# A change to a kernel

A Trainium2 kernel in raw Bass. Each change is traced through the code before it is run; then its result is given, and at the end why.

## The inputs

From the reference program:

~~~python
kernel_name = 'mk_gnn_preln_d2_gnn_r8_d3d61d'
~~~

The reference program's inputs, by name, type and shape:

~~~text
x: float32 [1250, 1024]
src: int32 [20000]
dst: int32 [20000]
edge_weight: float32 [20000]
L0_gnn_wenc: float32 [500, 1024]
L0_gnn_benc: float32 [500]
L0_gnn_wdec: float32 [1024, 500]
L0_gnn_bdec: float32 [1024]
L0_gnn_conv_weight: float32 [500, 500]
L0_gnn_lin_weight: float32 [500, 500]
L1_gnn_W: float32 [1024, 1024]
L1_gnn_b: float32 [1024]
~~~

## The kernel

This version passes the check below. Parts that the changes do not touch are left out, as marked.

~~~python
from contextlib import ExitStack
import concourse.bass as bass
from concourse import mybir
ALU = mybir.AluOpType
ACT = mybir.ActivationFunctionType
AX = mybir.AxisListType.X
F32 = mybir.dt.float32
F32R = mybir.dt.float32r
F16 = mybir.dt.float16
BF16 = mybir.dt.bfloat16
I32 = mybir.dt.int32
U32 = mybir.dt.uint32
NODES, D, F, EDGES = 1250, 1024, 500, 20000
P = 128
T = 10
KD = D // P
KF = 4
FP = KF * P
B = 2 * P
NB = 5
S = 500
NS = 3
W = 25
NW = NODES // W
WS = S // W
WC = W * T
SUB = 5
SD = W // SUB
KC = SD * T
ROWS = NODES // SD
EP = 125
RG = ROWS // EP
ALIGN = 16
ROW = 128
HC = EDGES // ALIGN // EP
CH = EDGES // EP
RING = 3
UNITS = 4
STG = 4
XBANKS = 6
LATE = 2
XRING = 6
WPARTS = 3
LAG = 2
SIGS = 4
FIRST = 6
AHEAD = 2
OPEN = 4.0
PAIR = 2
HSCALE = 1024.0
MAGIC = 12582912.0
EPS = 1e-5
KEY, SLO, W1, W2, W3 = range(5)
NODESP = P * T
HK = KD // 2
LEFTS = 4
ZCOLS = 2 * P * NB
PRODUCTS = (
# ... lines 59 to 66 left out
NP = len(PRODUCTS)
FINAL = {out: p for p, (_, _, out) in enumerate(PRODUCTS)}
CHAIN = {p: max([q for q in range(p) if PRODUCTS[q][1] == PRODUCTS[p][1]], default=None) for p in range(NP)}
LEFT_SUMS = {2: ((0, 0), (1, 0), (0, 0)), 4: ((0, 1), (0, 1), (0, 0)), 5: ((0, 0), (1, 1), (0, 0))}
RIGHTS = (
    (3, (0, 1), (0, 0)),
    (2, (1, 1), "before"),
    (6, (1, 0), "before"),
    (5, (1, 1), (0, 1)),
    (4, (1, 1), None),
    (0, (1, 0), None),
    (1, (0, 0), None),
)
NK = len(RIGHTS) - 2
RIGHT_AT = ((1, 2), (1, 13), (13, 14), (24, 24), (None, 25), (None, 34), (None, 36))
TRADES = ((0, 2), (1, None), (2, 3), (None, 4), (3, None), (4, 5), (None, 6))
def tile_rows(t):
    return min(P, NODES - P * t)
def feat_rows(f):
    return min(P, F - P * f)
def block_cols(b):
    return min(B, NODES - B * b)
def agg_cols(n):
    return min(S, NODES - S * n)
def schedule():
    def turn(b):
        return [("t", b, q) for q in range(KD // 2)]
    def statistics(b):
        return [("stats", 2 * b), ("stats", 2 * b + 1), ("var", 2 * b, 2 * b + 2), ("scale", 2 * b, 2 * b + 2)]
    def norms(b):
        return [("norm", 2 * b), ("norm", 2 * b + 1)]
    def encoder(b):
        return [("e", b, f) for f in range(KF)]
    def mix(*lists):
        return [s for _, _, s in sorted(((j + 0.5) / len(l), i, s) for i, l in enumerate(lists) for j, s in enumerate(l))]
    cut_we = [("cut", "we", k) for k in range(KD)]
    cut_wc = [("cut", "wc", k) for k in range(KF)]
    cut_wl = [("cut", "wl", k) for k in range(KF)]
    opening = [("swl", 0, f) for f in range(KF)]
    t0 = turn(0)
    lo = [("lo", *s) for s in t0]
    steps = statistics(0)[:3] + [("starts",), ("idents",)] + statistics(0)[3:] + norms(0) + statistics(1)[:3] + cut_we[:1]
    steps += t0[:1] + statistics(1)[3:] + cut_we[1:2] + t0[1:2] + lo[:2] + cut_we[2:3] + t0[2:] + cut_we[3:4] + lo[2:]
    steps += cut_we[4:6] + norms(1)[:1] + cut_we[6:] + norms(1)[1:] + [("parts",)]
    dense = encoder(0)[:PAIR] + [("fields",)] + turn(1) + statistics(2) + norms(2) + encoder(0)[PAIR:] + [("edges",)]
    for b in range(1, NB):
        e = encoder(b)
        dense += e[:1] + (turn(b + 1) if b + 1 < NB else [])
        if b == NB - 2:
            dense += [("load", "wc")]
        if b + 2 < NB:
            dense += mix(e[1:], statistics(b + 2) + norms(b + 2))
        elif b + 1 < NB:
            dense += e[1:]
        else:
            dense += e[1:2] + mix(e[2:], cut_wc)
    dense += [("load", "wl")] + [("g", t) for t in range(4)] + mix(cut_wl, [("g", t) for t in range(4, T)]) + opening[:2]
    def due(w):
        return w + OPEN * (NW - w) / NW
    stream = [(0, ("hot", 0)), (0, ("hot", 1))]
    for w in range(NW):
        stream += [(due(w), ("win", w))]
        if w == WS + STG:
            stream += [(due(w), ("raw", 0))]
        if w + 2 < NW:
            stream += [(due(w), ("hot", w + 2))]
    begin = dense.index(("edges",)) + 1
    total, spent, late = sum(s[0] in ("e", "g", "swl") for s in dense[begin:]), 0, []
    for i, s in enumerate(dense + [("end",)]):
        while stream and i >= begin and (stream[0][0] * total <= spent * NW or s[0] == "end"):
            if stream[0][1] == ("hot", 0):
                steps += [("lo", *g) for g in late]
                late = []
            steps += [stream.pop(0)[1]]
            if len(late) > LAG:
                steps += [("lo", *late.pop(0))]
        if s[0] != "end":
            steps += [s]
            if i >= begin:
                spent += s[0] in ("e", "g", "swl")
        if s[0] in ("e", "g", "t", "edges"):
            late += [s]
        if len(late) > LAG:
            steps += [("lo", *late.pop(0))]
    steps += [("lo", *g) for g in late]
    steps += [("general",)]
    for n in range(NS):
# ... lines 154 to 201 left out
def build(nc, x, edge_rows, heads_dst, nat_src, nat_dst, nat_w,
          wenc, benc, wdec, wconv, wlin, w1, b1, out):
    adj = nc.dram_tensor("adj_scratch", (P, NW, WC), F32).ap()
    rest = nc.dram_tensor("rest_scratch", (P, T, NODES), F16).ap()
    kept = nc.dram_tensor("right_scratch", (NK, P, 2, HK, D // 2), F32).ap()
    STEPS = schedule()
    banks_of, before_in_bank, accs, frees, his, last, turns = {}, {}, {}, {}, {}, {}, {}
    def bank_for(g, first, n):
        i = turns.get((first, n), 0)
        turns[first, n] = i + 1
        banks_of[g] = first + i % n
        before_in_bank[g] = last.get(banks_of[g])
        last[banks_of[g]] = g
    dense = (0, XBANKS)
    for s in STEPS:
        if s[0] == "p":
            dense = (0, 8)
        if s[0] == "swl":
            bank_for(("s", s[1], s[2]), *dense)
        elif s[0] in ("t", "e", "g", "z", "bias", "edges"):
            bank_for(s, *dense)
        elif s[0] == "o":
            if CHAIN[s[1]] is None:
                bank_for(s, *dense)
            else:
                banks_of[s] = banks_of["o", CHAIN[s[1]], s[2]]
                last[banks_of[s]] = s
        elif s[0] == "p":
            for i in range(2):
                bank_for((*s, i), *dense)
        if s[0] in ("t", "e", "g", "z", "bias", "s", "p", "o", "edges"):
            parts = {"s": KF, "p": 2}.get(s[0])
            for g in [s] if parts is None else [(*s, i) for i in range(parts)]:
                accs[g] = len(accs)
                if s[0] != "z":
# ... lines 237 to 244 left out
    with ExitStack() as ctx:
        base = (nc.sbuf_base + 31) // 32 * 32
        def at(name, shape, dt, off):
            n = 1
            for s in shape[1:]:
                n *= s
            assert base + off + n * (2 if dt in (F16, BF16) else 4) <= nc.sbuf_usable_end, name
            return nc.alloc_sbuf_tensor_at(name, shape, dt, offset=base + off)
        def sem(name):
            return ctx.enter_context(nc.semaphore(name))
        top = [0]
        def small(name, shape, dt):
            n = 1
            for s in shape[1:]:
                n *= s
            off = top[0]
            top[0] += (n * (2 if dt in (F16, BF16) else 4) + 31) // 32 * 32
            return at(name, shape, dt, off)
# ... lines 263 to 298 left out
        R_HT = (top[0] + 31) // 32 * 32
        R_C = R_HT + 40000
        R_H0T = R_HT + 4 * KD * ZCOLS + 4 * 8192 + 1024
        R_STG = R_H0T + 32768
        R_RAW = R_STG + 4000 + SIGS * B * 4
        R_G = R_RAW + 20000
        R_OX = R_G + 40960
        R_X = R_OX + (RING * SUB * (256 + 8 * KC) + 31) // 32 * 32
        R_END = R_X + 4 * 4096
        assert R_C + 32768 <= R_H0T and base + R_END <= nc.sbuf_usable_end, (base + R_END, nc.sbuf_usable_end)
        hT = [at(f"hT{i}", [P, KF, NODES], F32R, R_HT + 20000 * i) for i in range(2)]
        cnt = at("cnt", [P, T, NODESP], F16, R_C)
        h0T = [[at(f"h0T{b}{i}", [P, KD, B], F32R, R_H0T + 16384 * b + 8192 * i) for i in range(2)] for b in range(2)]
# ... lines 312 to 316 left out
        h0 = [at(f"h0_{i}", [P, D], F32, R_X + 4096 * i if i < 4 else R_G + 32768 + 4096 * (i - 4)) for i in range(XRING)]
        edges = at("edges", [EP, RG, 3, ROW], I32, R_RAW)
        er = [at(f"er{i}", [EP, RG, ROW], F32, R_RAW + 3072 + 1024 * i) for i in range(5)]
        fld = at("fld", [EP, 5, RG, ROW], BF16, R_RAW + 3072 + 1024 * 5)
        heads_i = at("heads_i", [EP, HC], I32, R_RAW + 10752)
        heads = at("heads", [EP, HC], F32, R_RAW + 10880)
        firsts = at("firsts", [EP, ROWS], F16, R_RAW + 11008)
        before = at("before", [EP, HC, ROWS], F16, R_C)
        wc = [at(f"wc{i}", [P, KF, F], F32R, R_X + 8000 * i) for i in range(2)]
        g_ = [at(f"g{i}", [P, T, F], F32R, R_G + 20000 * i) for i in range(2)]
# ... lines 327 to 333 left out
        rest16 = [at(f"rest16_{i}", [P, WC], F16, R_STG + 2016 + 512 * i) for i in range(2)]
        raw = at("raw", [P, WS, T, W], F32, R_RAW)
        a2 = at("a2", [P, T, NODESP], F16, R_OX)
        st = hT
        wd = [at("wd_hi", [P, KF, D], F32R, R_C + 16384), at("wd_lo", [P, KF, D], F32R, R_C)]
        x1_at = [4096 * i for i in range(4)] + [R_RAW - R_H0T + 3616 + 4096 * i for i in range(4)] + [R_RAW - R_H0T - 480, 16384]
        x1 = [at(f"x1_{t}", [P, D], F32, R_H0T + o) for t, o in enumerate(x1_at)]
        relu1 = at("relu1", [P, 2, D], F32, R_H0T + 20480)
        b1_bc = at("b1_bc", [P, D], F32, R_H0T + 29696)
        bt = at("bt", [P, D], F32, R_H0T + 33792)
        assert R_H0T + 58368 <= R_G
        h1 = [at("h1_hi", [P, T, D], F16, R_G), at("h1_lo", [P, T, D], F16, R_G + 20480)]
        zs = at("zs", [P, KD, ZCOLS], F32, R_HT)
        right_at = R_HT + 4 * KD * ZCOLS
        both = [at(f"right{i}", [P, 2, HK, D // 2], F32R, right_at + 16384 * i) for i in range(2)]
        right = [[both[i][:, j, :, :] for j in range(2)] for i in range(2)]
        second, whole = [[at(f"{n}{i}", [P, HK, D // 2], F32, right_at + 16384 * i + 8192 * j) for i in range(2)]
                        for j, n in enumerate(("second", "whole"))]
        left_at = R_H0T + 20480
        left = [at(f"left{j}", [P, LEFTS, HK, P], F32R, left_at + 2048 * LEFTS * j) for j in range(2)]
        assert right_at + 32768 <= R_H0T and left_at + 4096 * LEFTS <= R_RAW - 480
        cut_of = {
            "we": (at("we_raw", [P, KD, F], F32, R_G + 16000), we),
            "wc": (at("wc_raw", [P, KF, F], F32, R_X + 8000), wc),
            "wl": (at("wl_raw", [P, KF, F], F32, R_H0T + 8000), wl),
            "wd": (at("wd_raw", [P, KF, D], F32, R_C), wd),
        }
        bank = [ctx.enter_context(nc.psum_tensor(f"bank{i}", [128, 512], F32)) for i in range(8)]
        wbank = bank[XBANKS:]
        heads_in = sem("heads_in")
        before_ready = sem("before_ready")
        rows_in = sem("rows_in")
        benc_in = sem("benc_in")
        b1_in = sem("b1_in")
        x_in = [sem(f"x_in{t}") for t in range(T)]
        cut_in = {n: sem(f"{n}_in") for n in ("wc", "wl", "wd")}
        we_in = [sem(f"we_in{i}") for i in range(2)]
        w1_in = [sem(f"w1_in{i}") for i in range(len(RIGHTS))]
        kept_out = [sem(f"kept_out{i}") for i in range(NK)]
        kept_in = {p: sem(f"kept_in{p}") for p in range(2, NP)}
        zs_ready = sem("zs_ready")
        pad_ready = sem("pad_ready")
        summed = sem("summed")
        left_hi = sem("left_hi")
        left_ready = sem("left_ready")
        mixed = sem("mixed")
        right_hi = sem("right_hi")
        right_ready = sem("right_ready")
        raw_in = [sem(f"raw_in{n}") for n in range(NS)]
        raw_again = sem("raw_again")
        xb_in = [sem(f"xb_in{t}") for t in range(T)]
        stage_out = [sem(f"stage_out{i}") for i in range(STG)]
        out_done = sem("out_done")
        iotas = sem("iotas")
        idents = sem("idents")
        vec = sem("vec")
        blank = sem("blank")
        loops_in = sem("loops_in")
        flipped = sem("flipped")
        starts_acc = sem("starts_acc")
        starts_ready = sem("starts_ready")
# ... lines 395 to 403 left out
        stage_ready = sem("stage_ready")
        bias_rows = sem("bias_rows")
        dis_ready = sem("dis_ready")
        acc_ready = sem("acc_ready")
# ... lines 408 to 443 left out
        def acc_done(eng, g):
            eng.wait_ge(acc_ready, accs[g] + 1)
        def hi_done(eng, g):
            eng.wait_ge(hi_ready, his[g] + 1)
        def read_done(eng, g):
            if g[0] == "z":
                eng.wait_ge(zs_ready, KD * g[1] + g[2] + 1)
            else:
                eng.wait_ge(bank_free, frees[g] + 1)
        def cut_done(eng, name, k):
            eng.wait_ge(cut_ready[name], k + 1)
        def cut_lo(eng, ops, s):
            raw_w, parts = cut_of[s[1]]
            eng.wait_ge(cut_hi, cuts[s] + 1)
            ops.tensor_tensor(parts[1][:, s[2], :], raw_w[:, s[2], :], parts[0][:, s[2], :].bitcast(F32),
                              ALU.subtract).then_inc(cut_ready[s[1]], 1)
        def loaded(eng, name, k):
            eng.wait_ge(we_in[k * 2 // KD] if name == "we" else cut_in[name], 16)
        def side(b, place):
            t, h = place
            return zs[:, HK * h:HK * (h + 1), P * (2 * b + t):P * (2 * b + t + 1)]
        def slot_of(i):
            return (i + 1) % 2
        def left_free(eng, p, b):
            i = nth[p, b] - LEFTS
            if i >= 0:
                acc_done(eng, ("o", i // NB, i % NB))
        @block.sync
        def _(sp):
            def rows(a, t):
                return a[P * t:P * t + tile_rows(t), :]
            def load_raw(n, done):
                sp.dma_start(raw[:, 0:agg_cols(n) // W, :, :].rearrange("p w s d -> p w (s d)"),
                             adj[:, WS * n:WS * n + agg_cols(n) // W, :]).then_inc(done, 16)
            sp.dma_start(heads_i[:], heads_dst).then_inc(heads_in, 16)
            for t in range(XRING):
                sp.dma_start(h0[t][0:tile_rows(t), :], rows(x, t)).then_inc(x_in[t], 16)
# ... lines 481 to 485 left out
            for s in STEPS:
# ... lines 487 to 514 left out
                elif s[:2] == ("load", "w1"):
                    def fourth(h):
                        return w1[512 * h[0]:512 * (h[0] + 1), 512 * h[1]:512 * (h[1] + 1)].rearrange("(k p) f -> p k f", p=P)
                    def bring(i):
                        _, first, minus = RIGHTS[i]
                        sp.dma_start(whole[slot_of(i)][:], fourth(first)).then_inc(w1_in[i], 16)
                        if minus and minus != "before":
                            sp.dma_start(second[slot_of(i)][:], fourth(minus)).then_inc(w1_in[i], 16)
                    acc_done(sp, ("p", T - 1, 1))
                    for i in range(2):
# ... lines 525 to 571 left out
                            if b:
                                sp.wait_ge(rest_used, b)
                            sp.dma_start(a2_rest[:, :, 0:block_cols(b)], rest[:, :, B * b:B * b + block_cols(b)]).then_inc(rest_in, 16)
                            sp.wait_ge(rest_in, 16 * (b + 1))
                    sp.wait_ge(stage_ready, NW)
                elif s[0] == "o":
                    p, b = s[1:]
                    t, i = PRODUCTS[p][2]
                    if FINAL[t, i] == p:
                        half = slice(512 * i, 512 * (i + 1))
                        read_done(sp, s)
                        sp.dma_start(rows(out, 2 * b + t)[:, half], x1[2 * b + t][0:tile_rows(2 * b + t), half]).then_inc(out_done, 16)
            sp.wait_ge(out_done, 16 * 2 * T)
        @block.gpsimd
        def _(pool):
            def iota(o, pattern, first, step):
                nc.gpsimd.iota(o, pattern, base=first, channel_multiplier=step,
                               allow_small_or_imprecise_dtypes=True).then_inc(iotas, 1)
            iota(lane[:], [[1, 128]], 0, 0)
            iota(pcol[:], [[0, 1]], 0, 1)
            iota(firsts[:], [[SD, ROWS]], 0, 0)
            nc.gpsimd.memset(mv[:], 1.0).then_inc(iotas, 1)
            iota(wbase[:], [[-SD * EP, RG]], 0, -SD)
            iota(iota_s[:], [[1, 128]], 0, 0)
            iota(iota_k[:], [[1, WC]], 1, 0)
            nc.gpsimd.memset(epsc[:], EPS).then_inc(iotas, 1)
            nc.gpsimd.memset(ones[:], 1.0).then_inc(iotas, 1)
            nc.gpsimd.memset(ones16[:], 1.0).then_inc(iotas, 1)
            nc.gpsimd.memset(minus_half[:], -0.5).then_inc(iotas, 1)
            pool.wait_ge(iotas, 11)
            nc.gpsimd.memset(hT[0][96:128, KF - 1, :].bitcast(F32), 1.0).then_inc(bias_rows, 1)
            nc.gpsimd.memset(hT[1][96:128, KF - 1, :].bitcast(F32), 0.0).then_inc(bias_rows, 1)
            pool.wait_ge(bias_rows, 2)
            for s in STEPS:
                if s[0] == "starts":
                    pool.wait_ge(starts_ready, 1)
                    for j in range(RG):
                        nc.gpsimd.indirect_dma_start(edges[:, j, :, :].rearrange("p f e -> p (f e)"), None, edge_rows,
                                                     bass.IndirectOffsetOnAxis(ap=start[:, j:j + 1], axis=0)).then_inc(rows_in, 16)
                    nc.gpsimd.memset(cnt[:, :, NODES:NODESP], 0.0).then_inc(blank, 1)
                elif s[0] == "var":
                    t0, t1 = s[1:]
                    pool.wait_ge(var_ready, t0 // 2 + 1)
                    nc.gpsimd.tensor_tensor(std[:, t0:t1], dis[:, t0:t1], minus_half[:, 0:t1 - t0], ALU.pow).then_inc(power_ready, 1)
                elif s[0] == "general":
                    pool.wait_ge(missed_ready, 1)
                    m = pool.value_load(missed[0:1, 0:1], min_val=0, max_val=1)
                    with pool.If(m != 0):
                        pool.wait_ge(stage_ready, NW)
                        nc.gpsimd.memset(dacc[:], 0.0).then_inc(gen_deg, 1)
                        with pool.Fori(0, NW) as w:
                            pool.wait_ge(gen_deg, w + 1)
                            pool.wait_ge(gen_stage, 3 * w + 3)
                            nc.gpsimd.tensor_tensor(dacc[:], dacc[:], stage[:, 1, :], ALU.add).then_inc(gen_deg, 1)
                        pool.wait_ge(gen_deg, NW + 1)
                    pool.wait_ge(stage_ready, NW)
                elif s == ("load", "w1"):
                    acc_done(pool, ("p", T - 1, 1))
                    nc.gpsimd.memset(zs[:, :, NODES:ZCOLS], 0.0).then_inc(pad_ready, 1)
                elif s[0] == "z" and s[2] == 0:
                    b = s[1]
                    m = pool.value_load(missed[0:1, 0:1], min_val=0, max_val=1)
                    with pool.If(m != 0):
                        acc_done(pool, ("z", b - 1, KD - 1) if b else ("bias",))
                        nc.gpsimd.dma_start(a2_rest[:, :, 0:block_cols(b)], rest[:, :, B * b:B * b + block_cols(b)]).then_inc(rest_again, 16)
                        pool.wait_ge(rest_again, 16 * (b + 1))
                    pool.wait_ge(stage_ready, NW)
                elif s[0] == "share":
                    t = s[1]
                    n = tile_rows(t)
                    pool.wait_ge(bt_ready, t + 1)
                    pool.wait_ge(h1_ready, T)
                    nc.gpsimd.tensor_tensor(x1[t][0:n, :], x1[t][0:n, :], bt[0:n, :], ALU.add).then_inc(xo_ready, 1)
        @block.scalar
        def _(act):
            act.wait_ge(iotas, 11)
            nc.scalar.activation(csum[:, 0:1], epsc[:], ACT.Sigmoid)
            for s in STEPS:
# ... lines 650 to 663 left out
                elif s[0] == "cut":
                    raw_w, parts = cut_of[s[1]]
                    loaded(act, s[1], s[2])
                    nc.scalar.copy(parts[0][:, s[2], :], raw_w[:, s[2], :]).then_inc(cut_hi, 1)
                elif s[0] == "t":
                    b, q = s[1:]
# ... lines 670 to 675 left out
                elif s[0] == "e":
# ... lines 677 to 682 left out
                    if b == 0:
                        act.wait_ge(bias_rows, 2)
                    nc.scalar.activation(hT[0][0:m, f, B * b:B * b + n], bank[banks_of[s]][0:m, 0:n], ACT.Sigmoid,
                                         bias=benc_c[0:m, f:f + 1])
                    nc.scalar.activation(sig[0:m, i, 0:n], bank[banks_of[s]][0:m, 0:n], ACT.Sigmoid,
                                         bias=benc_c[0:m, f:f + 1]).then_inc(sig_ready, 1)
                elif s[0] == "g":
# ... lines 690 to 692 left out
                    nc.scalar.copy(g_[0][0:n, t, :], bank[banks_of[s]][0:n, 0:F]).then_inc(hi_ready, 1)
                elif s[0] == "parts":
                    act.wait_ge(rows_in, 16 * RG)
                    sf, df, a = [e[:] for e in er[0:3]]
                    nc.scalar.copy(fld[:, W1, :, :], edges[:, :, 2, :].bitcast(F32))
                    nc.scalar.activation(a, edges[:, :, 0, :], ACT.Copy, bias=-(P - 1) / (2.0 * P), scale=1.0 / P)
                    nc.scalar.copy(df, edges[:, :, 1, :])
                    nc.scalar.copy(sf, edges[:, :, 0, :]).then_inc(parts_ready, 1)
                elif s[0] == "edges":
                    act.wait_ge(cap_acc, 1)
                    for o, i, c in ((kkey[:], 0, 0), (skey[:], 0, ROWS), (wq[:, :, 0, :], 1, 0), (wq[:, :, 1, :], 1, ROWS)):
# ... lines 704 to 796 left out
                    nc.scalar.activation(bt[0:n, :], b1_bc[0:n, :], ACT.Copy, scale=cb[0:n, t:t + 1]).then_inc(bt_ready, 1)
        @block.vector
        def _(dve):
            chain = [0]
            v = nc.vector
            def link(ins):
                chain[0] += 1
                ins.then_inc(vec, 1)
                dve.wait_ge(vec, chain[0])
            def divide(o, tmp, a, n):
                link(v.tensor_scalar(tmp, a, 1.0 / n, -(n - 1) / (2.0 * n), ALU.mult, ALU.add))
                link(v.tensor_scalar(o, tmp, MAGIC, MAGIC, ALU.add, ALU.subtract))
            def statistics(t, src, n, rows):
                for i in range(2):
                    if n > 1 and i == 0:
                        dve.wait_ge(mv_ready, n - 1)
                    ins = v.bn_stats(stats[0:rows, t % 2, i, :], src[:, 512 * i:512 * (i + 1)])
                link(ins)
                v.bn_aggr(mv[0:rows, t, :], stats[0:rows, t % 2, :, :].rearrange("p a b -> p (a b)")).then_inc(mv_ready, 1)
            def norm1(t):
                n = tile_rows(t)
                dve.wait_ge(mv_ready, T + t + 1)
                dve.wait_ge(std_ready, t + 1)
                r, m = rstd[0:n, t:t + 1], nbias[0:n, t:t + 1]
                link(v.reciprocal(r, std[0:n, t:t + 1]))
                link(v.tensor_tensor(r, r, dis_s[0:n, t:t + 1], ALU.mult))
                v.scalar_tensor_tensor(m, mv[0:n, t, 0:1], -1.0, r, ALU.mult, ALU.mult).then_inc(rstd_ready, 1)
            dve.wait_ge(iotas, 2)
            v.tensor_scalar(ident[:], lane[:], pcol[:], None, ALU.is_equal).then_inc(idents, 1)
            dve.wait_ge(iotas, 4)
            dve.wait_ge(heads_in, 16)
            link(v.tensor_copy(heads[:], heads_i[:]))
            for c in range(HC):
                ins = v.tensor_scalar(before[:, c, :], firsts[:], heads[:, c:c + 1], None, ALU.is_gt)
            ins.then_inc(before_ready, 1)
            for s in STEPS:
                if s[0] == "stats":
                    t = s[1]
                    n = tile_rows(t)
                    dve.wait_ge(x_in[t], 16)
                    statistics(t, h0[t % XRING][0:n, :], t, n)
                elif s[0] == "starts":
                    dve.wait_ge(starts_acc, 1)
                    link(v.tensor_scalar(start_f[:], wbank[1][0:EP, 2 * ROWS + 2:2 * ROWS + 2 + RG], -1.0, 0.0, ALU.add, ALU.max))
                    v.tensor_copy(start[:], start_f[:]).then_inc(starts_ready, 1)
                elif s[0] == "idents":
                    dve.wait_ge(iotas, 11)
                    v.tensor_scalar(ident16[:], lane[:], pcol[:], None, ALU.is_equal)
                    v.tensor_scalar(identb[:], lane[:], pcol[:], None, ALU.is_equal).then_inc(idents, 1)
                elif s[0] == "var":
                    t0, t1 = s[1:]
                    dve.wait_ge(iotas, 11)
                    dve.wait_ge(mv_ready, t1)
                    v.tensor_scalar(dis[:, t0:t1], mv[:, t0:t1, 1], EPS, None, ALU.add).then_inc(var_ready, 1)
                elif s[0] == "scale":
                    t0, t1 = s[1:]
                    y, q, var = std[:, t0:t1], dsq[:, t0:t1], dis[:, t0:t1]
                    dve.wait_ge(power_ready, t0 // 2 + 1)
                    link(v.scalar_tensor_tensor(q, y, -0.5, y, ALU.mult, ALU.mult))
                    link(v.tensor_tensor(q, q, var, ALU.mult))
                    link(v.scalar_tensor_tensor(rstd[:, t0:t1], q, 1.5, y, ALU.add, ALU.mult))
                    v.scalar_tensor_tensor(nbias[:, t0:t1], mv[:, t0:t1, 0], -1.0, rstd[:, t0:t1], ALU.mult, ALU.mult).then_inc(rstd_ready, 1)
                elif s[0] == "cut":
                    cut_lo(dve, v, s)
                elif s[0] == "fields":
                    dve.wait_ge(parts_ready, 1)
                    wt = edges[:, :, 2, :].bitcast(F32)
                    sf, df, a, b, r = [e[:] for e in er]
                    f = [fld[:, i, :, :] for i in range(5)]
                    v.tensor_tensor(r, wt, f[W1], ALU.subtract)
                    link(v.tensor_scalar(b, a, MAGIC, MAGIC, ALU.add, ALU.subtract))
                    v.tensor_copy(f[W2], r)
                    link(v.tensor_tensor(df, df, wbase[:].unsqueeze(2).broadcast_to([EP, RG, ROW]), ALU.add))
                    v.tensor_tensor(f[W3], r, f[W2], ALU.subtract)
                    v.scalar_tensor_tensor(f[SLO], b, -float(P), sf, ALU.mult, ALU.add)
                    link(v.tensor_scalar(a, df, 0.0, None, ALU.is_ge))
                    link(v.scalar_tensor_tensor(sf, df, float(SD), a, ALU.is_lt, ALU.mult))
                    v.tensor_reduce(cap[:], sf.rearrange("p g e -> p (g e)"), AX, ALU.add)
                    link(v.scalar_tensor_tensor(a, b, float(SD), df, ALU.mult, ALU.add))
                    v.scalar_tensor_tensor(f[KEY], a, 1.0, sf, ALU.add, ALU.mult).then_inc(fields_ready, 1)
                elif s == ("lo", "edges"):
                    s = s[1:]
                    acc_done(dve, s)
# ... lines 880 to 882 left out
                elif s[0] == "hot":
# ... lines 884 to 897 left out
                    v.tensor_tensor(o_key[:, r, :, 1:, :].rearrange("p w n (c i) -> p w n c i", i=2), key.unsqueeze(2).broadcast_to(shape),
                                    wq[:, ws, :, :].unsqueeze(3).broadcast_to(shape), ALU.mult).then_inc(pair_ready, 1)
                elif s[:2] == ("lo", "t"):
                    s = s[1:]
                    b, q = s[1:]
                    n = block_cols(b)
                    hi_done(dve, s)
                    v.tensor_tensor(h0T[b % 2][1][:, 2 * q:2 * q + 2, 0:n],
                                    bank[banks_of[s]][:, 0:2 * B].rearrange("p (k n) -> p k n", k=2)[:, :, 0:n],
                                    h0T[b % 2][0][:, 2 * q:2 * q + 2, 0:n].bitcast(F32), ALU.subtract).then_inc(bank_free, 1)
                elif s[:2] == ("lo", "e"):
                    b, f = s[2:]
                    m, n = feat_rows(f), block_cols(b)
                    dve.wait_ge(sig_ready, b * KF + f + 1)
                    v.tensor_tensor(hT[1][0:m, f, B * b:B * b + n], sig[0:m, (b * KF + f) % SIGS, 0:n],
                                    hT[0][0:m, f, B * b:B * b + n].bitcast(F32), ALU.subtract).then_inc(bank_free, 1)
                elif s[:2] == ("lo", "g"):
                    s = s[1:]
                    t = s[1]
# ... lines 917 to 927 left out
                        def glink(ins):
                            n[0] += 1
                            ins.then_inc(gen_fields, 1)
                            dve.wait_ge(gen_fields, n[0])
# ... lines 932 to 945 left out
                        def keyed(m_, rel, hi_, width):
                            v.tensor_scalar(a, rel, 0.0, None, ALU.is_ge).then_inc(gen_fields, 1)
                            dve.wait_ge(gen_fields, m_ + 1)
                            v.scalar_tensor_tensor(a, rel, float(width), a, ALU.is_lt, ALU.mult).then_inc(gen_fields, 1)
                            dve.wait_ge(gen_fields, m_ + 2)
                            v.scalar_tensor_tensor(d_, hi_, float(width), rel, ALU.mult, ALU.add).then_inc(gen_fields, 1)
                            dve.wait_ge(gen_fields, m_ + 3)
                            v.scalar_tensor_tensor(key, d_, 1.0, a, ALU.add, ALU.mult).then_inc(gen_fields, 1)
# ... lines 954 to 1019 left out
                elif s[0] == "degrees":
# ... lines 1021 to 1030 left out
                    link(v.tensor_scalar(dis_s[:], dis[:], HSCALE, None, ALU.mult))
                    link(v.tensor_copy(dis16[:, :, 0], dis_s[:]))
                    v.tensor_tensor(dis16[:, :, 1], dis_s[:], dis16[:, :, 0], ALU.subtract).then_inc(dis_ready, 1)
                    dve.wait_ge(dis_ready, 1)
# ... lines 1035 to 1043 left out
                elif s[0] == "stats1":
                    t = s[1]
                    read_done(dve, ("p", t, 1))
                    statistics(t, x1[t][0:tile_rows(t), :], T + t, tile_rows(t))
                elif s[0] == "norm1":
                    norm1(s[1])
# ... lines 1050 to 1072 left out
                elif s[0] == "mix":
                    i, k = s[1:]
                    if RIGHTS[i][2] == "before":
                        dve.wait_ge(w1_in[i], 16)
                        if (i - 1, k) in mixes:
                            dve.wait_ge(mixed, mixes[i - 1, k])
                        minus = whole[slot_of(i - 1)]
                    else:
                        dve.wait_ge(w1_in[i], 32)
                        minus = second[slot_of(i)]
                    v.tensor_tensor(whole[slot_of(i)][:, k, :], whole[slot_of(i)][:, k, :], minus[:, k, :],
                                    ALU.subtract).then_inc(mixed, 1)
# ... lines 1085 to 1091 left out
                elif s[0] == "right":
                    i, k = s[1:]
                    dve.wait_ge(right_hi, HK * i + k + 1)
                    if i + 1 < len(RIGHTS) and RIGHTS[i + 1][2] == "before":
                        dve.wait_ge(mixed, mixes[i + 1, k])
                    v.tensor_tensor(right[slot_of(i)][1][:, k, :], whole[slot_of(i)][:, k, :],
# ... lines 1098 to 1110 left out
        def _(pe):
            def take(g):
                if before_in_bank[g] is not None:
                    read_done(pe, before_in_bank[g])
                elif banks_of[g] >= XBANKS:
                    pe.wait_ge(stage_ready, NW)
                return bank[banks_of[g]]
            def product(o, lhs, rhs, first, last):
                pe.matmul(o, lhs[0], rhs[0], start=first, stop=False, skip_group_check=True)
                pe.matmul(o, lhs[0], rhs[1], start=False, stop=False, skip_group_check=True)
                return pe.matmul(o, lhs[1], rhs[0], start=False, stop=last, skip_group_check=True)
            def layer1_z(o, b, f, tiles, parts):
                c = block_cols(b)
                for k in tiles:
                    n = tile_rows(k)
                    pe.wait_ge(h1_ready, k + 1)
                    pe.wait_ge(flipped, 16 * T)
                    for part in parts:
                        if part:
                            pe.wait_ge(rest_again, 16 * (b + 1))
                        moving = a2_rest[0:n, k, 0:c] if part else a2[0:n, k, B * b:B * b + c]
                        for i in range(2):
                            ins = pe.matmul(o, h1[i][0:n, k, 128 * f:128 * (f + 1)], moving,
                                            start=(k == 0 and part == 0 and i == 0),
                                            stop=(k == T - 1 and part == parts[-1] and i == 1),
                                            skip_group_check=True)
                return ins
            def layer1(parts):
                for s in STEPS[STEPS.index(("layer1",)) + 1:]:
                    if s[0] == "bias":
# ... lines 1141 to 1143 left out
                        for k in range(T):
                            n = tile_rows(k)
                            for t in range(T):
                                ins = pe.matmul(o[0:tile_rows(t), 2 * t:2 * t + 2], a2[0:n, k, P * t:P * t + tile_rows(t)],
                                                dis16[0:n, k, :], start=(k == 0 and t == 0), stop=(k == T - 1 and len(parts) == 1),
                                                skip_group_check=True)
                        if len(parts) > 1:
                            for b in range(NB):
                                pe.wait_ge(rest_in, 16 * (b + 1))
# ... lines 1153 to 1161 left out
                    elif s[0] == "z":
                        b, f = s[1:]
                        c = block_cols(b)
                        if b == 0 and f < FIRST:
                            if f == 0:
                                banks = []
                                for i in range(FIRST):
                                    banks += [take(("z", 0, i))]
                                    layer1_z(banks[i][:, 0:c], 0, i, range(T - LATE), parts)
                            ins = layer1_z(banks[f][:, 0:c], 0, f, range(T - LATE, T), parts)
                        else:
                            ins = layer1_z(take(s)[:, 0:c], b, f, range(T), parts)
                        ins.then_inc(acc_ready, 1)
                    elif s[0] == "o":
                        p, b = s[1:]
                        slot = nth[p, b] % LEFTS
                        if CHAIN[p] is None:
                            o = take(s)
                        else:
                            o = bank[banks_of[s]]
                            read_done(pe, ("o", CHAIN[p], b))
                        pe.wait_ge(left_ready, nth[p, b] + 1)
                        if p < 2:
                            pe.wait_ge(right_ready, HK * (made[p] + 1))
                        else:
                            pe.wait_ge(kept_in[p], 16)
                        for k in range(HK):
                            ins = product(o[:], [left[j][:, slot, k, :] for j in range(2)], [right[p % 2][j][:, k, :] for j in range(2)],
                                          CHAIN[p] is None and k == 0, k == HK - 1)
                        ins.then_inc(acc_ready, 1)
            pe.wait_ge(iotas, 11)
            pe.wait_ge(before_ready, 1)
            for j in range(RG):
                for c in range(HC):
                    ins = pe.matmul(wbank[1][0:EP, 2 * ROWS + 2 + j:2 * ROWS + 3 + j], before[:, c, EP * j:EP * (j + 1)], ones16[0:EP, :],
                                    start=(j == 0 and c == 0), stop=(c == HC - 1), skip_group_check=True)
            ins.then_inc(starts_acc, 1)
            for s in STEPS:
                if s[0] == "edges":
                    pe.wait_ge(fields_ready, 1)
                    for i, (o, c) in enumerate(((wbank[0], 0), (wbank[0], ROWS), (wbank[1], 0), (wbank[1], ROWS), (take(s), 0))):
                        for j in range(RG):
                            ins = pe.matmul(o[:, c + EP * j:c + EP * (j + 1)], fld[:, i, j, :], identb[0:EP, 0:EP],
                                            start=(c == 0 and j == 0), stop=True, skip_group_check=True)
                        if i == 3:
                            ins.then_inc(fields_turned, 1)
                    ins.then_inc(acc_ready, 1)
                    pe.matmul(wbank[0][0:1, 2 * ROWS:2 * ROWS + 1], cap[:], ones[0:EP, 0:1], start=False, stop=True,
                              skip_group_check=True).then_inc(cap_acc, 1)
                elif s[0] == "win":
                    w = s[1]
                    r = w % RING
                    if w >= 2:
                        pe.wait_ge(stage_ready, w - 1)
                    pe.wait_ge(pair_ready, w + 1)
                    for i in range(SUB):
                        o = wbank[w % 2][:, 2 * KC * i:2 * KC * (i + 1)]
                        pe.matmul(o, o_src[:, r, i, :], o_key[:, r, i, 0:2, :], start=(i == 0), stop=False, skip_group_check=True)
                        pe.matmul(o[:, KC:2 * KC], o_src[:, r, i, :], o_key[:, r, i, 2, :], start=False, stop=False,
                                  skip_group_check=True)
                        ins = pe.matmul(o[:, KC:2 * KC], o_src[:, r, i, :], o_key[:, r, i, 3, :], start=False, stop=(i == SUB - 1),
                                        skip_group_check=True)
                    ins.then_inc(pair_used, 1)
                elif s[0] == "t":
                    b, q = s[1:]
                    o = take(s)
                    ahead = [(g, 0) for g in range(KD // 2)] if s == ("t", 0, 0) else []
                    rest_of = [(q, 1)] if b == 0 else [(q, 0), (q, 1)]
                    for g, j in ahead + rest_of:
                        t = 2 * b + j
                        n = tile_rows(t)
# ... lines 1233 to 1239 left out
                elif s[0] == "e":
                    b, f = s[1:]
                    if b == 0 and f < PAIR:
                        group = range(PAIR) if f == 0 else ()
                    else:
                        group = (f,)
# ... lines 1246 to 1254 left out
                elif s[0] == "g":
# ... lines 1256 to 1259 left out
                    for k in range(KF):
                        cut_done(pe, "wc", k)
                        r = feat_rows(k)
                        ins = product(o, [hT[i][0:r, k, P * t:P * t + n] for i in range(2)],
                                      [wc[i][0:r, k, :] for i in range(2)], k == 0, k == KF - 1)
                    ins.then_inc(acc_ready, 1)
                elif s[0] == "general":
                    pe.wait_ge(missed_ready, 1)
                    m = pe.value_load(missed[0:1, 0:1], min_val=0, max_val=1)
                    with pe.If(m != 0):
                        def pair(k, first):
                            pe.wait_ge(gen_pair, k + 1)
                            key, o = gen_key[:], wbank[0]
                            pe.matmul(o[:, 0:WC], gen_src[0][:], key, start=first, stop=False, skip_group_check=True)
                            for part in gen_src[1:]:
                                ins = pe.matmul(o[:, WC:2 * WC], part[:], key, start=False, stop=False, skip_group_check=True)
                            ins.then_inc(gen_used, 1)
                        def counted(k, first):
                            pe.wait_ge(gen_pair, k + NW * CH + 1)
                            pe.matmul(wbank[0][:, 0:WC], gen_src[0][:], gen_key[:], start=first, stop=False,
                                      skip_group_check=True).then_inc(gen_used, 1)
                        pe.wait_ge(stage_ready, NW)
# ... lines 1282 to 1293 left out
                elif s[0] == "swl":
# ... lines 1295 to 1297 left out
                    for k in range(KF):
                        cut_done(pe, "wl", k)
                        r = feat_rows(k)
                        ins = product(o, [wl[i][0:r, k, P * f:P * f + m] for i in range(2)],
                                      [hT[i][0:r, k, S * n:S * n + c] for i in range(2)], k == 0, False)
                    if f == KF - 1:
                        ins.then_inc(wl_used, 1)
# ... lines 1305 to 1338 left out
def kernel(**inputs):
# ... lines 1340 to 1343 left out
    def rows(v, pad):
        v = np.concatenate([v, np.full(ROW + ALIGN, pad, v.dtype)]).view(np.int32)
        return np.lib.stride_tricks.sliding_window_view(v, ROW)[0:EDGES + ALIGN:ALIGN]
    def natural(v):
        return np.ascontiguousarray(v.reshape(EP, CH))
    def padded(v):
        return np.ascontiguousarray(np.concatenate([v, np.zeros((FP - len(v), *v.shape[1:]), v.dtype)]))
    arrays = {
        "x": a["x"],
        "edge_rows": np.concatenate([rows(a["src"], 0), rows(a["dst"], -1), rows(a["edge_weight"], 0)], axis=1),
        "heads_dst": np.ascontiguousarray(a["dst"][::ALIGN].reshape(EP, HC)),
        "nat_src": natural(a["src"]), "nat_dst": natural(a["dst"]), "nat_w": natural(a["edge_weight"]),
        "wenc": np.ascontiguousarray(a["L0_gnn_wenc"].T),
# ... lines 1357 to 1362 left out
    args = [nc.dram_tensor(n, v.shape, mybir.dt.from_np(v.dtype), kind="ExternalInput").ap() for n, v in arrays.items()]
    out = nc.dram_tensor("out", (NODES, D), F32, kind="ExternalOutput").ap()
# ... lines 1365 to 1368 left out
~~~

## The check

Each version is built for the chip and then run in the instruction-level simulator with its race detector on. The run must end, and the outputs must be finite and agree with the reference within bounds. A version can fail by a data race, a semaphore race, a deadlock, NaN or inf, wrong values, a read of memory that it has not written, or a refusal by the build. The simulator fills memory that was never written with NaN and refuses most reads of bytes that still belong to an earlier tile.

## Change 1, to the kernel above

~~~diff
--- before.py
+++ after.py
@@ -105,10 +105,13 @@
     opening = [("swl", 0, f) for f in range(KF)]
     t0 = turn(0)
     lo = [("lo", *s) for s in t0]
-    steps = statistics(0)[:3] + [("starts",), ("idents",)] + statistics(0)[3:] + norms(0) + statistics(1)[:3] + cut_we[:1]
-    steps += t0[:1] + statistics(1)[3:] + cut_we[1:2] + t0[1:2] + lo[:2] + cut_we[2:3] + t0[2:] + cut_we[3:4] + lo[2:]
-    steps += cut_we[4:6] + norms(1)[:1] + cut_we[6:] + norms(1)[1:] + [("parts",)]
-    dense = encoder(0)[:PAIR] + [("fields",)] + turn(1) + statistics(2) + norms(2) + encoder(0)[PAIR:] + [("edges",)]
+    first, second, third = statistics(0), statistics(1), statistics(2)
+    steps = first + second[:1] + [("starts",)] + norms(0)[:1] + second[1:2] + cut_we[:1] + norms(0)[1:] + cut_we[1:3]
+    steps += t0[:1] + second[2:3] + t0[1:2] + lo[:2] + t0[2:3] + lo[2:3] + cut_we[3:6] + t0[3:] + lo[3:] + cut_we[6:]
+    steps += [("parts",)] + second[3:] + norms(1)
+    e, t1 = encoder(0), turn(1)
+    dense = e[:2] + third[:1] + [("fields",)] + e[2:3] + t1[:1] + third[1:2] + t1[1:2] + third[2:3] + t1[2:] + third[3:] + e[3:]
+    dense += norms(2) + [("idents",), ("edges",)]
     for b in range(1, NB):
         e = encoder(b)
         dense += e[:1] + (turn(b + 1) if b + 1 < NB else [])
@@ -361,6 +364,7 @@
         bank = [ctx.enter_context(nc.psum_tensor(f"bank{i}", [128, 512], F32)) for i in range(8)]
         wbank = bank[XBANKS:]
         heads_in = sem("heads_in")
+        heads_ready = sem("heads_ready")
         before_ready = sem("before_ready")
         rows_in = sem("rows_in")
         benc_in = sem("benc_in")
@@ -599,15 +603,21 @@
             nc.gpsimd.memset(ones16[:], 1.0).then_inc(iotas, 1)
             nc.gpsimd.memset(minus_half[:], -0.5).then_inc(iotas, 1)
             pool.wait_ge(iotas, 11)
-            nc.gpsimd.memset(hT[0][96:128, KF - 1, :].bitcast(F32), 1.0).then_inc(bias_rows, 1)
-            nc.gpsimd.memset(hT[1][96:128, KF - 1, :].bitcast(F32), 0.0).then_inc(bias_rows, 1)
-            pool.wait_ge(bias_rows, 2)
+            pool.wait_ge(heads_in, 16)
+            nc.gpsimd.tensor_copy(heads[:], heads_i[:]).then_inc(heads_ready, 1)
+            pool.wait_ge(heads_ready, 1)
+            for c in range(HC):
+                ins = nc.gpsimd.tensor_scalar(before[:, c, :], firsts[:], heads[:, c:c + 1], None, ALU.is_gt)
+            ins.then_inc(before_ready, 1)
             for s in STEPS:
                 if s[0] == "starts":
                     pool.wait_ge(starts_ready, 1)
                     for j in range(RG):
                         nc.gpsimd.indirect_dma_start(edges[:, j, :, :].rearrange("p f e -> p (f e)"), None, edge_rows,
                                                      bass.IndirectOffsetOnAxis(ap=start[:, j:j + 1], axis=0)).then_inc(rows_in, 16)
+                    nc.gpsimd.memset(hT[0][96:128, KF - 1, :].bitcast(F32), 1.0).then_inc(bias_rows, 1)
+                    nc.gpsimd.memset(hT[1][96:128, KF - 1, :].bitcast(F32), 0.0).then_inc(bias_rows, 1)
+                    pool.wait_ge(bias_rows, 2)
                     nc.gpsimd.memset(cnt[:, :, NODES:NODESP], 0.0).then_inc(blank, 1)
                 elif s[0] == "var":
                     t0, t1 = s[1:]
@@ -824,11 +834,6 @@
             dve.wait_ge(iotas, 2)
             v.tensor_scalar(ident[:], lane[:], pcol[:], None, ALU.is_equal).then_inc(idents, 1)
             dve.wait_ge(iotas, 4)
-            dve.wait_ge(heads_in, 16)
-            link(v.tensor_copy(heads[:], heads_i[:]))
-            for c in range(HC):
-                ins = v.tensor_scalar(before[:, c, :], firsts[:], heads[:, c:c + 1], None, ALU.is_gt)
-            ins.then_inc(before_ready, 1)
             for s in STEPS:
                 if s[0] == "stats":
                     t = s[1]
@@ -1199,6 +1204,7 @@
             for s in STEPS:
                 if s[0] == "edges":
                     pe.wait_ge(fields_ready, 1)
+                    pe.wait_ge(idents, 2)
                     for i, (o, c) in enumerate(((wbank[0], 0), (wbank[0], ROWS), (wbank[1], 0), (wbank[1], ROWS), (take(s), 0))):
                         for j in range(RG):
                             ins = pe.matmul(o[:, c + EP * j:c + EP * (j + 1)], fld[:, i, j, :], identb[0:EP, 0:EP],
~~~

### Trace

1. Hunks in diff order.
 - `schedule`: reorders stats/var/scale/norm, `cut we`, `t`, `lo t`, `parts`, `fields` and the first encoder steps; `("idents",)` moves to just before `("edges",)`. PSUM banks, `accs`, `frees` and `his` are re-derived from it.
 - New semaphore `heads_ready`.
 - GpSimd prologue: gains the `heads` copy and the `before` compares; loses the two hT memsets and their wait.
 - GpSimd `starts`: the hT memsets and `bias_rows` wait arrive after the indirect DMAs, ahead of the `cnt` memset.
 - VectorE prologue: loses `heads_in`, the `heads` copy, and `before` with its increment.
 - TensorE `edges`: gains `pe.wait_ge(idents, 2)`.

2. Is every step still emitted exactly once? `first` is whole. `second` is cut as [:1],[1:2],[2:3],[3:]. `third` is cut the same way. `cut_we` is [:1],[1:3],[3:6],[6:]. `norms(0)` is [:1],[1:]. `t0` is [:1],[1:2],[2:3],[3:], and `lo` is [:2],[2:3],[3:]. `e` is [:2],[2:3],[3:], and `t1` is [:1],[1:2],[2:]. `norms(1)` and `norms(2)` are whole. Nothing is lost or doubled. `e` is rebound in the loop, harmlessly. Part of `schedule` is left out, so a later use of the new names cannot be checked.

3. Statistics order on VectorE: stats 0, 1, var(0,2), scale(0,2), stats 2, starts, stats 3, cuts, var(2,4), and so on. Slot `t % 2`: stats 2 waits `mv_ready` 1 (aggregate of 0), stats 3 waits 2, stats 4 waits 3, stats 5 waits 4. Each slot's last reader is finished. var(2,4) waits `mv_ready` 4, and stats 3 is ahead of it. scale(2,4) waits `power_ready` 2, which GpSimd gives in var order. The reads of `dis` and `std` are covered through var_ready then power_ready. The pairs rise 0, 2, 4, so the counts keep their meaning.

4. Can the moved scale(2,4) starve norms? `norms(1)` comes after `second[3:]`, and `norms(2)` after `third[3:]`. The norm body is left out; its producer precedes it in program order in both cases.

5. Banks by hand, six in rotation: t00..t03 → 0,1,2,3; e00 → 4; e01 → 5; e02 → 0; t10 → 1; t11 → 2; t12 → 3; t13 → 4; e03 → 5; edges → 0. Predecessors: e02 needs lo t00, t10 needs lo t01, t13 needs lo e00, e03 needs lo e01, edges needs lo e02. With LAG 2 the lo steps fall so: after e02 lo e00, after t10 lo e01, after t11 lo e02, after t12 lo t10, after t13 lo t11, after e03 lo t12, after edges lo t13. Every needed release precedes its taker in the common order. The lo order equals the producing order, so a rising `bank_free` count fits; the assignment of `frees` is left out.

6. The paired encoder group: e00 produces f=0 and 1 together. `e[:2]` keeps them adjacent, with banks 4 and 5 in hand and acc numbers consecutive. All eight `cut we` steps precede e00 on ScalarE and VectorE. `sig` slots 0..3 are first uses for b=0.

7. h0T reuse: e02 and e03 read h0T[0]; t1 writes h0T[1]; turn(2) writes h0T[0] and still comes after e03, in the b=1 trip. The ScalarE wait is left out, but the relation it must express still has its producer earlier. The `ahead` transposes of t00 touch tile 0 only; tile 1's norm is `norms(0)[1:]`, before t0. Tiles 4 and 5 sit in h0[4] and h0[5], loaded up front, with `x_in` waited by stats.

8. Deadlock between engines? All loops walk one STEPS list, so a cycle needs a wait on a later step. GpSimd's prologue needs only iotas and the `heads_in` DMA. TensorE needs `before_ready`, then gives `starts_acc`. VectorE at starts waits for it after stats 2 and gives `starts_ready`. GpSimd passes var(0,2) first, which needs only VectorE's earlier var, then starts. VectorE's scale(0,2) waits for GpSimd's power, which waits only on the prologue and VectorE's earlier var. `parts` on ScalarE waits `rows_in`, given by starts. `fields` waits `parts_ready`, earlier in order. No backward edge is seen.

9. `idents`: the earlier TensorE `edges` had no idents wait, its identb being covered by `fields_ready` issued behind the idents step. Now idents comes after fields, so that cover is gone. The new `pe.wait_ge(idents, 2)` replaces it: the second increment rides on the identb write, on an in-order engine behind ident16. Does any earlier `t` step wait for 2? If so VectorE's lo t00 would block before idents and hang. The wait lines in `t` are left out. The printed design gives `ident` its own increment to 1, and ident16/identb are not needed by the fp32 transposes; the new wait in edges would be redundant if t waited for 2. This remains the residual doubt.

10. `idents` itself reads `lane` and `pcol`, from GpSimd iotas covered by `wait_ge(iotas, 11)`. An overwriter of `lane` between would have to be unseen; it is read under the same name for `ident`.

11. GpSimd's new work. `heads_i` is written by the DMA; `wait_ge(heads_in, 16)` is the full count. `heads` is written, then `wait_ge(heads_ready, 1)` precedes its pointer-scalar reads. `firsts` comes from an iota, covered by `iotas` 11. Operands are all in SBUF: int32 to fp32 copy, fp16 in and out with an fp32 [P,1] scalar. The Trainium skill's GPSIMD Engine Reference bars only PSUM there, and none is touched; it does not list compare ops in detail, so a small build doubt stays. Values up to 1250 are exact in fp16 (below 2048).

12. Ten compares, an increment on the last only. The reference says the instruction completes when all eight cores finish, and each core takes its own 16 partitions in order. The last completing thus implies the earlier nine, which cover the same partitions. TensorE's read of `before` is ordered.

13. `before` is 10·250·2 = 5000 bytes at R_C. The `cnt` pad for t=0 is bytes 2500..2560, overlapping it. The memset runs after `starts_ready`, which follows `starts_acc`, hence after TensorE's reads. The overlap is closed. `heads` at +10880 and `firsts` at +11008 (to 11508) lie past fld's end at +10752, and the indirect DMA's edges end at +3072.

14. Late hT memsets: partitions 96..127 of chunk 3 overlap encoder rows 96..115. ScalarE's `if b == 0: act.wait_ge(bias_rows, 2)` precedes its first hT write; VectorE writes hT[1] only after `sig_ready`. GpSimd reaches starts well before e00. hT at R_HT ends at R_C, clear of `before`, and the later time of the memset meets no printed alias there.

15. Removed VectorE lines: the `link` chain is counted in Python, so its numbers shift together. `before_ready` and `heads_in` each still have one producer and a waiter. PSUM: wbank[1] columns 502..503 are read by VectorE at starts before fields, and edges writes that bank after `fields_ready`, so they do not collide.

16. Weighing: no certain fault is found. The riskiest new access is TensorE's identb read, closed by `pe.wait_ge(idents, 2)`; next is `before` on GpSimd, closed by `before_ready` on the last compare. The remaining risk is an unseen idents wait in `t` or a builder rule for the GpSimd compare. The forecast is a pass.

Verdict before the run: it passes the check (chance of passing: 84 in 100).

### Result

The version passed the check. It also gave the right result on a Trainium2 chip.

## Why change 1 passed

A near version failed with a data race:

~~~text
RaceCondition: Serialization hazard (Pool instruction with Q7 core 0 writing SBUF partitions 96-111 then Pool instruction with Q7 core 6 writing SBUF partitions 96-111): the earlier instruction is Pool instruction #32 and engine Pool is only synchronized with Pool instructions through #28 when the current instruction issues; two Q7 cores both reading, or both writing, the same 16 SBUF partitions at the same time can corrupt data and hang the Pool engine (seen on trn2 hardware). Make the Pool engine wait for the earlier instruction's completion before it issues the current one.
Earlier instruction:
[cut]
~~~

From that version to this one:

~~~diff
--- before.py
+++ after.py
@@ -618,5 +618,5 @@
                     nc.gpsimd.memset(hT[0][96:128, KF - 1, :].bitcast(F32), 1.0).then_inc(bias_rows, 1)
                     nc.gpsimd.memset(hT[1][96:128, KF - 1, :].bitcast(F32), 0.0).then_inc(bias_rows, 1)
-                    pool.wait_ge(starts_acc, 1)
+                    pool.wait_ge(bias_rows, 2)
                     nc.gpsimd.memset(cnt[:, :, NODES:NODESP], 0.0).then_inc(blank, 1)
                 elif s[0] == "var":
~~~

The easiest place to break is GpSimd's `starts` branch. The change puts `memset(hT[0][96:128, ...])` and `memset(hT[1][96:128, ...])` directly ahead of `memset(cnt[...])`. By the message's rule, cores are counted from the operand's start partition: the hT memsets start at 96, so core 0 writes 96-111, while `cnt` starts at 0, so core 6 writes 96-111. The GPSIMD page adds that consecutive Pool instructions are no barrier between cores.

`pool.wait_ge(bias_rows, 2)` keeps it right: both hT memsets increment `bias_rows`. The near version had `pool.wait_ge(starts_acc, 1)` there, which TensorE had already given before `starts_ready`. It therefore ordered neither memset, and the message reports Pool synchronized only through #28 when #32 mattered. The buffers are not named, but core 0 on 96-111 followed by core 6 fits this pair of printed writes. The kernel before the change had the same wait behind the memsets in the prologue.

The entry side also holds: `pool.wait_ge(starts_ready, 1)` follows TensorE's use of `before` (last compare's `before_ready`) and VectorE's `power_ready` wait in `scale`, so earlier start-0 Pool writes are complete.

The trace in hindsight. No step decided it on the real risk: step 14 followed the moved memsets but only for overlap with encoder rows and aliases, never for cores 0 and 6 on partitions 96-111. Step 16 is false in "The riskiest new access is TensorE's identb read": the near run shows the memset pair guarded by `bias_rows` to be the sharper one. The counts recomputed hold: 5000 bytes for `before`, 2500..2560 for the pad, columns 502..503, and the bank rotation. Steps 4, 7 and 9 rested on left-out bodies; step 9's account of the transposes needing only the first increment was a guess. The result settles that `t` does not hang on idents, and that the GpSimd compares build.

To carry over. When a Pool memset starting at a nonzero partition is moved next to Pool instructions starting at partition 0, map the Q7 cores from each start partition and check that a wait or an explicit drain makes the earlier instruction complete before Pool issues the later one.
